# A change to a kernel

A Trainium2 kernel in raw Bass. Each change is traced through the code before it is run; then its result is given, and at the end why.

## The inputs

From the reference program:

~~~python
kernel_name = 'mk_dlrm_tower_d1_rec_r8_6b107f'
~~~

The reference program's inputs, by name, type and shape:

~~~text
r_dense_features: float32 [512, 128]
ids: int32 [512, 26]
tbl_0: float32 [125000, 128]
tbl_1: float32 [12500, 128]
tbl_2: float32 [1000, 128]
tbl_3: float32 [12500, 128]
tbl_4: float32 [1000, 128]
tbl_5: float32 [1250, 128]
tbl_6: float32 [1000, 128]
tbl_7: float32 [12500, 128]
tbl_8: float32 [1250, 128]
tbl_9: float32 [1250, 128]
tbl_10: float32 [12500, 128]
tbl_11: float32 [1250, 128]
tbl_12: float32 [1250, 128]
tbl_13: float32 [1000, 128]
tbl_14: float32 [1000, 128]
tbl_15: float32 [1250, 128]
tbl_16: float32 [1250, 128]
tbl_17: float32 [1000, 128]
tbl_18: float32 [1000, 128]
tbl_19: float32 [12500, 128]
tbl_20: float32 [1250, 128]
tbl_21: float32 [12500, 128]
tbl_22: float32 [12500, 128]
tbl_23: float32 [1000, 128]
tbl_24: float32 [1000, 128]
tbl_25: float32 [1250, 128]
W_top1: float32 [607, 512]
b_top1: float32 [512]
W_top2: float32 [512, 256]
b_top2: float32 [256]
W_top3: float32 [256, 1]
~~~

## The kernel

This version passes the check below.

~~~python
from contextlib import ExitStack
import numpy as np
import concourse.bass as bass
from concourse import mybir
F32 = mybir.dt.float32
F32R = mybir.dt.float32r
I32 = mybir.dt.int32
ALU = mybir.AluOpType
ACT = mybir.ActivationFunctionType
P = 128
BATCH, DIM, FIELDS = 512, 128, 26
TILES = BATCH // P
SLOTS = FIELDS + 1
HALF = (SLOTS - 1) // 2
H1, H2 = 512, 256
ONEHOT = [2, 4, 6, 13, 14, 17, 18, 23]
GATHERED = [f for f in range(FIELDS) if f not in ONEHOT]
NOH = len(ONEHOT)
FIXED = 1 + NOH
OH_ROWS = 1000
OH_PART = 125
OH_CH = OH_ROWS // OH_PART
DVE_CH = [OH_CH - 1 - j % 2 for j in range(NOH)]
GROUP = [4, 3, 3, 3, 3, 2]
GROUPS = len(GROUP)
GROUP_AT = [sum(GROUP[:i]) for i in range(GROUPS + 1)]
assert GROUP_AT[-1] == len(GATHERED) and GROUPS % 2 == 0 and GROUPS == NOH - 2 and SLOTS % 2 == 1
NEAR = SLOTS - HALF
ZCH = 3
ZF = SLOTS // ZCH
ZK = ZF * HALF
ETS = SLOTS + 1
BLK = 32
QUADS = P // BLK
NT1, NT2 = H1 // P, H2 // P
def slot_fields():
    return [0] + [1 + f for f in ONEHOT] + [1 + f for f in GATHERED]
def w1_pair_rows():
    of = slot_fields()
    rows = []
    for f in range(SLOTS):
        for step in range(1, HALF + 1):
            a, b = sorted((of[f], of[(f + step) % SLOTS]))
            if a == 0:
                rows.append(DIM + b - 1)
            else:
                i, j = a - 1, b - 1
                rows.append(DIM + FIELDS + i * FIELDS - i * (i + 1) // 2 + j - i - 1)
    return rows
def dlrm_tower(nc, ids, ids_oh, dense_t, oh_tables, tables, w1_pairs, w1_dense, w2, w3, b1, b2, ident, rows, out):
    ctx = ExitStack()
    with ctx:
        def sb(name, shape, dt=F32):
            return ctx.enter_context(nc.sbuf_tensor(name, shape, dt))
        def psum(name, shape):
            return ctx.enter_context(nc.psum_tensor(name, shape, F32))
        def sem(name):
            return ctx.enter_context(nc.semaphore(name))
        ids_sb = sb("ids_sb", [P, TILES * FIELDS], I32)
        ids_bc = sb("ids_bc", [OH_PART, NOH, BATCH], I32)
        ident_sb = sb("ident_sb", [P, P])
        rows_sb = sb("rows_sb", [OH_PART, 2 * OH_CH + 1])
        raw = sb("raw", [OH_PART, 2, OH_CH * DIM])
        hi = sb("hi", [OH_PART, 2, OH_CH, DIM], F32R)
        lo = sb("lo", [OH_PART, 2, OH_CH, DIM], F32R)
        onehot = sb("onehot", [OH_PART, 2, OH_CH, BATCH], F32R)
        dist = sb("dist", [OH_PART, BATCH])
        fixed = sb("fixed", [P, FIXED, BATCH])
        got = sb("got", [P, len(GATHERED), DIM])
        vecs = sb("vecs", [P, P, ETS])
        zfull = sb("zfull", [P, SLOTS + HALF, BLK])
        pairs = sb("pairs", [P, SLOTS, HALF])
        zt = sb("zt", [ZK, ZCH, P])
        w1p_sb = sb("w1p_sb", [ZK, ZCH, H1])
        w1d_sb = sb("w1d_sb", [P, 2, H1])
        w1s_sb = sb("w1s_sb", [P, H1])
        w2_sb = sb("w2_sb", [P, NT1, H2])
        w3_sb = sb("w3_sb", [P, NT2])
        b1_sb = sb("b1_sb", [P, NT1])
        b2_sb = sb("b2_sb", [P, NT2])
        h1 = sb("h1", [P, NT1, P])
        h2 = sb("h2", [P, NT2, BATCH])
        y_sb = sb("y_sb", [P, TILES])
        turn_ps = [psum(f"turn_ps{i}", [P, 512]) for i in range(2)]
        gram_ps = psum("gram_ps", [P, BLK, BLK])
        zt_ps = psum("zt_ps", [P, 512])
        h1_ps = [psum(f"h1_ps{i}", [P, 512]) for i in range(2)]
        h2_ps = psum("h2_ps", [P, 512])
        h2_at = [h2_ps[:, 0:P], h1_ps[0][:, 0:P]]
        y_ps = zt_ps[:, ZCH * P:ZCH * P + TILES]
        ids_in = sem("ids_in")
        rows_in = sem("rows_in")
        bc_in = [sem(f"bc_in{j}") for j in range(NOH)]
        table_in = [sem(f"table_in{i}") for i in range(2)]
        ident_in = sem("ident_in")
        dense_in = sem("dense_in")
        weights_in = sem("weights_in")
        gathered = [sem(f"gathered{i}") for i in range(GROUPS)]
        hi_ready = sem("hi_ready")
        lo_ready = sem("lo_ready")
        oh_dve = sem("oh_dve")
        dist_ready = sem("dist_ready")
        oh_act = sem("oh_act")
        looked_up = sem("looked_up")
        fixed_ready = sem("fixed_ready")
        turned = sem("turned")
        vecs_fixed = sem("vecs_fixed")
        vecs_moved = sem("vecs_moved")
        gram_cleared = sem("gram_cleared")
        gram_done = sem("gram_done")
        z_ready = sem("z_ready")
        near_ready = sem("near_ready")
        pairs_ready = sem("pairs_ready")
        zt_done = sem("zt_done")
        zt_ready = sem("zt_ready")
        w1_summed = sem("w1_summed")
        h1_done = sem("h1_done")
        h1a_ready = sem("h1a_ready")
        h1b_ready = sem("h1b_ready")
        h2_done = sem("h2_done")
        h2_ready = sem("h2_ready")
        h2_far_ready = sem("h2_far_ready")
        y_done = sem("y_done")
        y_ready = sem("y_ready")
        out_done = sem("out_done")
        def walk(f0, f1):
            z = zfull[:]
            return bass.AP(z.tensor, z.offset + BLK + (BLK + 1) * f0, [z.ap[0], [BLK + 1, f1 - f0], [BLK, HALF]])
        block = ctx.enter_context(nc.Block())
        @block.sync
        def _(sp):
            sp.dma_start(ids_sb[:], ids).then_inc(ids_in, 16)
            for j in range(NOH):
                if j >= 2:
                    sp.wait_ge(lo_ready, j - 1)
                sp.dma_start(ids_bc[:, j, :], ids_oh[j:j + 1, :].to_broadcast([OH_PART, BATCH])).then_inc(bc_in[j], 16)
                if j >= 1:
                    sp.dma_start(raw[:, j % 2, :], oh_tables[j]).then_inc(table_in[j % 2], 16)
                if j == 1:
                    sp.dma_start(ident_sb[:], ident).then_inc(ident_in, 16)
            sp.dma_start(fixed[:, 0, :], dense_t).then_inc(dense_in, 16)
            for there, here in ((w1p_sb, w1_pairs), (w1d_sb, w1_dense), (w2_sb, w2), (w3_sb, w3), (b1_sb, b1), (b2_sb, b2)):
                sp.dma_start(there[:], here).then_inc(weights_in, 16)
            sp.wait_ge(y_ready, 1)
            sp.dma_start(out, y_sb[:]).then_inc(out_done, 16)
            sp.wait_ge(out_done, 16)
        @block.gpsimd
        def _(pool):
            pool.wait_ge(ids_in, 16)
            for t in range(TILES):
                for i in range(GROUPS):
                    if t > 0:
                        pool.wait_ge(turned, GROUPS * (t - 1) + i + 1)
                    for k in range(GROUP_AT[i], GROUP_AT[i + 1]):
                        at = t * FIELDS + GATHERED[k]
                        nc.gpsimd.indirect_dma_start(
                            out=got[:, k, :], out_offset=None, in_=tables[k],
                            in_offset=bass.IndirectOffsetOnAxis(ap=ids_sb[:, at:at + 1], axis=0),
                        ).then_inc(gathered[i], 16)
        @block.scalar
        def _(act):
            act.dma_start(rows_sb[:], rows).then_inc(rows_in, 16)
            act.dma_start(raw[:, 0, :], oh_tables[0]).then_inc(table_in[0], 16)
            def look_up(j):
                if j < NOH:
                    act.wait_ge(table_in[j % 2], 16 * (j // 2 + 1))
                    if j >= 2:
                        act.wait_ge(looked_up, j - 1)
                    nc.scalar.activation(hi[:, j % 2].rearrange("p c d -> p (c d)"), raw[:, j % 2, :],
                                         ACT.Copy).then_inc(hi_ready, 1)
                    act.wait_ge(bc_in[j], 16)
                    act.wait_ge(rows_in, 16)
                    for c in range(DVE_CH[j], OH_CH):
                        n = sum(OH_CH - m for m in DVE_CH[:j]) + c - DVE_CH[j]
                        if n > 0:
                            act.wait_ge(oh_act, n)
                        nc.scalar.activation(dist[:], ids_bc[:, j, :], ACT.Square,
                                             bias=rows_sb[:, OH_CH + c:OH_CH + c + 1]).then_inc(dist_ready, 1)
                        act.wait_ge(dist_ready, n + 1)
                        nc.scalar.activation(onehot[:, j % 2, c, :], dist[:], ACT.Relu,
                                             bias=rows_sb[:, 2 * OH_CH:], scale=-1.0).then_inc(oh_act, 1)
                if j >= 1:
                    act.wait_ge(looked_up, j)
                    nc.scalar.activation(fixed[:, j, :], h1_ps[(j - 1) % 2][:, 0:BATCH],
                                         ACT.Copy).then_inc(fixed_ready, 1)
            def move_group(t, i):
                act.wait_ge(turned, GROUPS * t + i + 1)
                nc.scalar.activation(
                    vecs[:, :, FIXED + GROUP_AT[i]:FIXED + GROUP_AT[i + 1]].rearrange("d b s -> d s b"),
                    turn_ps[i % 2][:, 0:GROUP[i] * P].rearrange("d (s b) -> d s b", s=GROUP[i]),
                    ACT.Copy).then_inc(vecs_moved, 1)
            def move_fixed(t):
                nc.scalar.activation(vecs[:, :, 0:FIXED].rearrange("d b s -> d s b"),
                                     fixed[:, :, bass.ds(t * P, P)], ACT.Copy).then_inc(vecs_fixed, 1)
            def relu_h1a(t):
                act.wait_ge(h1_done, 2 * t + 1)
                if not (isinstance(t, int) and t == 0):
                    act.wait_ge(h2_done, NT2 * t)
                for n in range(NT1 // 2):
                    nc.scalar.activation(h1[:, n, :], h1_ps[0][:, n * P:(n + 1) * P], ACT.Relu,
                                         bias=b1_sb[:, n:n + 1]).then_inc(h1a_ready, 1)
            def relu_h2(t):
                act.wait_ge(h2_done, NT2 * t + 1)
                nc.scalar.activation(h2[:, 0, bass.ds(t * P, P)], h2_at[0], ACT.Relu, bias=b2_sb[:, 0:1]).then_inc(h2_ready, 1)
            def near_pairs(t):
                act.wait_ge(z_ready, 2 * t + 1)
                if not (isinstance(t, int) and t == 0):
                    act.wait_ge(zt_done, t)
                nc.scalar.activation(pairs[:, 0:NEAR, :], walk(0, NEAR), ACT.Copy).then_inc(near_ready, 1)
            for j in range(NOH):
                look_up(j)
                if j >= 2:
                    move_group(0, j - 2)
            act.wait_ge(fixed_ready, NOH - 1)
            act.wait_ge(dense_in, 16)
            nc.scalar.activation(vecs[:, :, 0:NOH].rearrange("d b s -> d s b"), fixed[:, 0:NOH, 0:P],
                                 ACT.Copy).then_inc(vecs_fixed, 1)
            act.wait_ge(looked_up, NOH)
            last_sum = h1_ps[(NOH - 1) % 2]
            nc.scalar.activation(vecs[:, :, NOH], last_sum[:, 0:P], ACT.Copy).then_inc(vecs_fixed, 1)
            nc.scalar.activation(fixed[:, NOH, :], last_sum[:, 0:BATCH], ACT.Copy).then_inc(fixed_ready, 1)
            act.wait_ge(weights_in, 6 * 16)
            with act.Fori(1, TILES) as t:
                act.wait_ge(gram_done, t)
                move_group(t, 0)
                move_group(t, 1)
                near_pairs(t - 1)
                act.wait_ge(fixed_ready, NOH)
                move_fixed(t)
                for i in range(2, GROUPS - 1):
                    move_group(t, i)
                relu_h1a(t - 1)
                move_group(t, GROUPS - 1)
                relu_h2(t - 1)
            near_pairs(TILES - 1)
            relu_h1a(TILES - 1)
            relu_h2(TILES - 1)
            act.wait_ge(y_done, 1)
            nc.scalar.activation(y_sb[:], y_ps, ACT.Copy).then_inc(y_ready, 1)
        @block.vector
        def _(dve):
            nc.vector.memset(gram_ps[:], 0.0).then_inc(gram_cleared, 1)
            for j in range(NOH):
                dve.wait_ge(bc_in[j], 16)
                dve.wait_ge(rows_in, 16)
                if j >= 2:
                    dve.wait_ge(looked_up, j - 1)
                for c in range(DVE_CH[j]):
                    nc.vector.tensor_scalar(onehot[:, j % 2, c, :], ids_bc[:, j, :], rows_sb[:, c:c + 1], None,
                                            ALU.is_equal).then_inc(oh_dve, 1)
                    if c == 3:
                        dve.wait_ge(hi_ready, j + 1)
                        nc.vector.tensor_tensor(lo[:, j % 2].rearrange("p c d -> p (c d)"), raw[:, j % 2, :],
                                                hi[:, j % 2].rearrange("p c d -> p (c d)"),
                                                ALU.subtract).then_inc(lo_ready, 1)
            dve.wait_ge(weights_in, 6 * 16)
            nc.vector.tensor_tensor(w1s_sb[:], w1d_sb[:, 0, :], w1d_sb[:, 1, :], ALU.add).then_inc(w1_summed, 1)
            def pair_products(t):
                later = not (isinstance(t, int) and t == 0)
                dve.wait_ge(gram_done, t + 1)
                if later:
                    dve.wait_ge(near_ready, t)
                    dve.wait_ge(pairs_ready, t)
                nc.vector.transpose(zfull[:, 0:SLOTS, :], gram_ps[:, :, 0:SLOTS].rearrange("q b g -> q g b")
                                    ).then_inc(z_ready, 1)
                nc.vector.transpose(zfull[:, SLOTS:, :], gram_ps[:, :, 0:HALF].rearrange("q b g -> q g b")
                                    ).then_inc(z_ready, 1)
                dve.wait_ge(z_ready, 2 * t + 2)
                if later:
                    dve.wait_ge(zt_done, t)
                nc.vector.tensor_copy(pairs[:, NEAR:, :], walk(NEAR, SLOTS)).then_inc(pairs_ready, 1)
            def zt_copy(t):
                dve.wait_ge(zt_done, t + 1)
                if not (isinstance(t, int) and t == 0):
                    dve.wait_ge(h1_done, 2 * t)
                nc.vector.tensor_copy(zt[:].rearrange("k c b -> k (c b)"), zt_ps[0:ZK, 0:ZCH * P]
                                      ).then_inc(zt_ready, 1)
            def relu_h1b(t):
                dve.wait_ge(h1_done, 2 * t + 2)
                if not (isinstance(t, int) and t == 0):
                    dve.wait_ge(h2_done, NT2 * t)
                for n in range(NT1 // 2, NT1):
                    m = n - NT1 // 2
                    nc.vector.tensor_scalar(h1[:, n, :], h1_ps[1][:, m * P:(m + 1) * P], b1_sb[:, n:n + 1], 0.0,
                                            ALU.add, ALU.max).then_inc(h1b_ready, 1)
            def relu_h2_far(t):
                dve.wait_ge(h2_done, NT2 * t + 2)
                nc.vector.tensor_scalar(h2[:, 1, bass.ds(t * P, P)], h2_at[1], b2_sb[:, 1:2], 0.0, ALU.add, ALU.max
                                        ).then_inc(h2_far_ready, 1)
            pair_products(0)
            zt_copy(0)
            relu_h1b(0)
            with dve.Fori(1, TILES) as t:
                pair_products(t)
                relu_h2_far(t - 1)
                zt_copy(t)
                relu_h1b(t)
            relu_h2_far(TILES - 1)
        @block.tensor
        def _(pe):
            def look_up(j):
                if j >= 2:
                    pe.wait_ge(fixed_ready, j - 1)
                for c in range(OH_CH):
                    if c < DVE_CH[j]:
                        pe.wait_ge(oh_dve, sum(DVE_CH[:j]) + c + 1)
                    else:
                        pe.wait_ge(oh_act, sum(OH_CH - m for m in DVE_CH[:j]) + c - DVE_CH[j] + 1)
                    if c == 0:
                        pe.wait_ge(hi_ready, j + 1)
                    nc.tensor.matmul(h1_ps[j % 2][:, 0:BATCH], hi[:, j % 2, c, :], onehot[:, j % 2, c, :],
                                     start=(c == 0), stop=False)
                pe.wait_ge(lo_ready, j + 1)
                for c in range(OH_CH):
                    last = nc.tensor.matmul(h1_ps[j % 2][:, 0:BATCH], lo[:, j % 2, c, :], onehot[:, j % 2, c, :],
                                            start=False, stop=(c == OH_CH - 1))
                last.then_inc(looked_up, 1)
            def turn_group(t, i):
                pe.wait_ge(gathered[i], 16 * GROUP[i] * t + 16 * GROUP[i])
                if not (isinstance(t, int) and t == 0 and i < 2):
                    pe.wait_ge(vecs_moved, GROUPS * t + i - 1)
                for k in range(GROUP[i]):
                    last = nc.tensor.transpose(turn_ps[i % 2][:, k * P:(k + 1) * P], got[:, GROUP_AT[i] + k, :],
                                               ident_sb[:])
                last.then_inc(turned, 1)
            def gram(t):
                pe.wait_ge(vecs_fixed, t + 2)
                pe.wait_ge(vecs_moved, GROUPS * t + GROUPS)
                if not (isinstance(t, int) and t == 0):
                    pe.wait_ge(z_ready, 2 * t)
                for b in range(BLK):
                    for j in range(QUADS):
                        v = vecs[:, BLK * j + b, 0:SLOTS]
                        last = nc.tensor.matmul(gram_ps[BLK * j:BLK * j + SLOTS, b, 0:SLOTS], v, v,
                                                start=True, stop=True)
                last.then_inc(gram_done, 1)
            def turn_pairs(t):
                pe.wait_ge(near_ready, t + 1)
                if not (isinstance(t, int) and t == 0):
                    pe.wait_ge(zt_ready, t)
                for c in range(ZCH):
                    if ZF * (c + 1) > NEAR >= ZF * c:
                        pe.wait_ge(pairs_ready, t + 1)
                    last = nc.tensor.transpose(zt_ps[0:ZK, c * P:(c + 1) * P],
                                               pairs[:, ZF * c:ZF * (c + 1), :].rearrange("b f s -> b (f s)"),
                                               ident_sb[:])
                last.then_inc(zt_done, 1)
            def layer1_dense(t):
                for n in range(NT1):
                    bank, col = h1_ps[n // 2], (n % 2) * P
                    if n % 2 == 0 and not (isinstance(t, int) and t == 0):
                        pe.wait_ge(h1a_ready if n == 0 else h1b_ready, NT1 // 2 * t)
                        if n == 0:
                            pe.wait_ge(h2_far_ready, t)
                    nc.tensor.matmul(bank[:, col:col + P], w1s_sb[:, n * P:(n + 1) * P],
                                     fixed[:, 0, bass.ds(t * P, P)], start=(n % 2 == 0), stop=False,
                                     skip_group_check=True)
            def layer1_pairs(t, parts):
                pe.wait_ge(zt_ready, t + 1)
                for n in parts:
                    bank, col = h1_ps[n // 2], (n % 2) * P
                    for c in range(ZCH):
                        last = nc.tensor.matmul(bank[:, col:col + P], w1p_sb[:, c, n * P:(n + 1) * P], zt[:, c, :],
                                                start=False, stop=(c == ZCH - 1), skip_group_check=True)
                    if n % 2 == 1:
                        last.then_inc(h1_done, 1)
            def layer2(t):
                if not (isinstance(t, int) and t == 0):
                    pe.wait_ge(h2_ready, t)
                for m in range(NT2):
                    for n in range(NT1):
                        if m == 0:
                            half = NT1 // 2
                            pe.wait_ge(h1a_ready if n < half else h1b_ready, half * t + n % half + 1)
                        last = nc.tensor.matmul(h2_at[m], w2_sb[:, n, m * P:(m + 1) * P],
                                                h1[:, n, :], start=(n == 0), stop=(n == NT1 - 1))
                    last.then_inc(h2_done, 1)
            def layer3(t):
                pe.wait_ge(h2_ready, t + 1)
                pe.wait_ge(h2_far_ready, t + 1)
                for m in range(NT2):
                    last = nc.tensor.matmul(y_ps[:, t:t + 1], h2[:, m, t * P:(t + 1) * P], w3_sb[:, m:m + 1],
                                            start=(m == 0), stop=(m == NT2 - 1))
                if t == TILES - 1:
                    last.then_inc(y_done, 1)
            early = {1: [(0, 0)], 2: [(0, 1)], 3: [(0, 2)], 4: [(0, 3)], 5: [(0, 4)], 6: [(0, 5), (1, 0)], 7: [(1, 1)]}
            for j in range(NOH):
                look_up(j)
                if j == 0:
                    pe.wait_ge(ident_in, 16)
                for t, i in early.get(j, []):
                    turn_group(t, i)
            pe.wait_ge(gram_cleared, 1)
            gram(0)
            pe.wait_ge(weights_in, 6 * 16)
            pe.wait_ge(w1_summed, 1)
            with pe.Fori(1, TILES) as t:
                turn_group(t, 2)
                turn_pairs(t - 1)
                turn_group(t, 3)
                layer1_dense(t - 1)
                turn_group(t, 4)
                layer1_pairs(t - 1, range(NT1 - 1))
                turn_group(t, 5)
                layer1_pairs(t - 1, [NT1 - 1])
                gram(t)
                layer2(t - 1)
                with pe.If(t < TILES - 1):
                    turn_group(t + 1, 0)
                    turn_group(t + 1, 1)
            turn_pairs(TILES - 1)
            layer1_dense(TILES - 1)
            layer1_pairs(TILES - 1, range(NT1))
            for t in range(TILES - 2):
                layer3(t)
            layer2(TILES - 1)
            layer3(TILES - 2)
            layer3(TILES - 1)
def kernel(**inputs):
    import concourse.bacc as bacc
    from concourse.bass_utils import run_bass_kernel_spmd
    a = {k: np.asarray(v) for k, v in inputs.items()}
    ids = a["ids"]
    w1 = a["W_top1"]
    row_of = (OH_CH * np.arange(OH_PART)[:, None] + np.arange(OH_CH)[None, :]).astype(np.float32)
    rows = np.concatenate([row_of, -row_of, np.ones((OH_PART, 1), np.float32)], axis=1)
    arrays = {
        "ids": ids.reshape(P, TILES * FIELDS),
        "ids_oh": np.stack([ids[:, f].reshape(P, TILES).T.reshape(BATCH) for f in ONEHOT]),
        "dense_t": a["r_dense_features"].reshape(P, TILES, DIM).transpose(2, 1, 0).reshape(DIM, BATCH),
        "oh_tables": np.stack([a[f"tbl_{f}"].reshape(OH_PART, OH_CH * DIM) for f in ONEHOT]),
        "w1_pairs": w1[w1_pair_rows()].reshape(ZCH, ZK, H1).transpose(1, 0, 2),
        "w1_dense": np.stack([w1[:DIM], w1[-DIM:]], axis=1),
        "w2": a["W_top2"].reshape(NT1, P, H2).transpose(1, 0, 2),
        "w3": a["W_top3"].reshape(NT2, P).T,
        "b1": a["b_top1"].reshape(NT1, P).T,
        "b2": a["b_top2"].reshape(NT2, P).T,
        "ident": np.eye(P, dtype=np.float32),
        "rows": rows,
    }
    for f in GATHERED:
        arrays[f"tbl_{f}"] = a[f"tbl_{f}"]
    arrays = {k: np.ascontiguousarray(v) for k, v in arrays.items()}
    nc = bacc.Bacc("TRN2", target_bir_lowering=False, num_devices=1)
    d = {k: nc.dram_tensor(k, v.shape, mybir.dt.from_np(v.dtype), kind="ExternalInput").ap()
         for k, v in arrays.items()}
    y = nc.dram_tensor("y", (BATCH, 1), F32, kind="ExternalOutput").ap()
    dlrm_tower(nc, d["ids"], d["ids_oh"], d["dense_t"], [d["oh_tables"][j] for j in range(NOH)],
               [d[f"tbl_{f}"] for f in GATHERED], d["w1_pairs"], d["w1_dense"], d["w2"], d["w3"],
               d["b1"], d["b2"], d["ident"], d["rows"], y.rearrange("(p t) o -> p (t o)", t=TILES))
    r = run_bass_kernel_spmd(nc, [arrays], core_ids=[0])
    return r.results[0]["y"]
~~~

## The check

Each version is built for the chip and then run in the instruction-level simulator with its race detector on. The run must end, and the outputs must be finite and agree with the reference within bounds. A version can fail by a data race, a semaphore race, a deadlock, NaN or inf, wrong values, a read of memory that it has not written, or a refusal by the build. The simulator fills memory that was never written with NaN and refuses most reads of bytes that still belong to an earlier tile.

## Change 1, to the kernel above

~~~diff
--- before.py
+++ after.py
@@ -11,7 +11,6 @@
 BATCH, DIM, FIELDS = 512, 128, 26
 TILES = BATCH // P
 SLOTS = FIELDS + 1
-HALF = (SLOTS - 1) // 2
 H1, H2 = 512, 256
 ONEHOT = [2, 4, 6, 13, 14, 17, 18, 23]
 GATHERED = [f for f in range(FIELDS) if f not in ONEHOT]
@@ -24,11 +23,24 @@
 GROUP = [4, 3, 3, 3, 3, 2]
 GROUPS = len(GROUP)
 GROUP_AT = [sum(GROUP[:i]) for i in range(GROUPS + 1)]
-assert GROUP_AT[-1] == len(GATHERED) and GROUPS % 2 == 0 and GROUPS == NOH - 2 and SLOTS % 2 == 1
-NEAR = SLOTS - HALF
+LATE_GROUPS = 2
+EARLY_GROUPS = GROUPS - LATE_GROUPS
+EARLY = FIXED + GROUP_AT[EARLY_GROUPS]
+LATE = SLOTS - EARLY
+HALF = EARLY // 2
+LATE_HALF = (LATE - 1) // 2
 ZCH = 3
-ZF = SLOTS // ZCH
-ZK = ZF * HALF
+ZK = HALF * HALF
+ZB = HALF * (HALF - 1)
+ZL = LATE * EARLY
+ZC = ZL + LATE * LATE_HALF
+assert GROUP_AT[-1] == len(GATHERED) and GROUPS % 2 == 0 and GROUPS == NOH - 2
+assert EARLY % 2 == 0 and LATE % 2 == 1 and ZC <= ZK <= P
+Z_WRAP = EARLY
+Z_LATE = Z_WRAP + HALF - 1
+Z_LATE_WRAP = Z_LATE + LATE
+Z_ROWS = Z_LATE_WRAP + LATE_HALF
+Z_STEPS = 4
 ETS = SLOTS + 1
 BLK = 32
 QUADS = P // BLK
@@ -36,16 +48,23 @@
 def slot_fields():
     return [0] + [1 + f for f in ONEHOT] + [1 + f for f in GATHERED]
 def w1_pair_rows():
+    chunks = [
+        [(f, f + step) for f in range(HALF) for step in range(1, HALF + 1)],
+        [(f, (f + step) % EARLY) for f in range(HALF, EARLY) for step in range(1, HALF)],
+        [(EARLY + k, f) for k in range(LATE) for f in range(EARLY)]
+        + [(EARLY + k, EARLY + (k + step) % LATE) for k in range(LATE) for step in range(1, LATE_HALF + 1)],
+    ]
     of = slot_fields()
     rows = []
-    for f in range(SLOTS):
-        for step in range(1, HALF + 1):
-            a, b = sorted((of[f], of[(f + step) % SLOTS]))
+    for chunk in chunks:
+        rows.append([])
+        for f, g in chunk:
+            a, b = sorted((of[f], of[g]))
             if a == 0:
-                rows.append(DIM + b - 1)
+                rows[-1].append(DIM + b - 1)
             else:
                 i, j = a - 1, b - 1
-                rows.append(DIM + FIELDS + i * FIELDS - i * (i + 1) // 2 + j - i - 1)
+                rows[-1].append(DIM + FIELDS + i * FIELDS - i * (i + 1) // 2 + j - i - 1)
     return rows
 def dlrm_tower(nc, ids, ids_oh, dense_t, oh_tables, tables, w1_pairs, w1_dense, w2, w3, b1, b2, ident, rows, out):
     ctx = ExitStack()
@@ -68,8 +87,8 @@
         fixed = sb("fixed", [P, FIXED, BATCH])
         got = sb("got", [P, len(GATHERED), DIM])
         vecs = sb("vecs", [P, P, ETS])
-        zfull = sb("zfull", [P, SLOTS + HALF, BLK])
-        pairs = sb("pairs", [P, SLOTS, HALF])
+        zfull = sb("zfull", [P, Z_ROWS, BLK])
+        pairs = sb("pairs", [P, ZCH, ZK])
         zt = sb("zt", [ZK, ZCH, P])
         w1p_sb = sb("w1p_sb", [ZK, ZCH, H1])
         w1d_sb = sb("w1d_sb", [P, 2, H1])
@@ -109,8 +128,9 @@
         gram_cleared = sem("gram_cleared")
         gram_done = sem("gram_done")
         z_ready = sem("z_ready")
-        near_ready = sem("near_ready")
-        pairs_ready = sem("pairs_ready")
+        pairs_padded = sem("pairs_padded")
+        pairs_act = sem("pairs_act")
+        pairs_dve = sem("pairs_dve")
         zt_done = sem("zt_done")
         zt_ready = sem("zt_ready")
         w1_summed = sem("w1_summed")
@@ -123,9 +143,13 @@
         y_done = sem("y_done")
         y_ready = sem("y_ready")
         out_done = sem("out_done")
-        def walk(f0, f1):
+        def walk(row, slot, count, steps):
             z = zfull[:]
-            return bass.AP(z.tensor, z.offset + BLK + (BLK + 1) * f0, [z.ap[0], [BLK + 1, f1 - f0], [BLK, HALF]])
+            return bass.AP(z.tensor, z.offset + BLK * row + slot, [z.ap[0], [BLK + 1, count], [BLK, steps]])
+        chunk0 = pairs[:, 0, :].rearrange("b (f s) -> b f s", s=HALF), walk(1, 0, HALF, HALF)
+        chunk1 = pairs[:, 1, 0:ZB].rearrange("b (f s) -> b f s", s=HALF - 1), walk(HALF + 1, HALF, HALF, HALF - 1)
+        late_early = pairs[:, 2, 0:ZL].rearrange("b (k f) -> b k f", f=EARLY), zfull[:, Z_LATE:Z_LATE + LATE, 0:EARLY]
+        late_late = pairs[:, 2, ZL:ZC].rearrange("b (k s) -> b k s", s=LATE_HALF), walk(Z_LATE + 1, EARLY, LATE, LATE_HALF)
         block = ctx.enter_context(nc.Block())
         @block.sync
         def _(sp):
@@ -194,19 +218,18 @@
                                      fixed[:, :, bass.ds(t * P, P)], ACT.Copy).then_inc(vecs_fixed, 1)
             def relu_h1a(t):
                 act.wait_ge(h1_done, 2 * t + 1)
-                if not (isinstance(t, int) and t == 0):
-                    act.wait_ge(h2_done, NT2 * t)
                 for n in range(NT1 // 2):
                     nc.scalar.activation(h1[:, n, :], h1_ps[0][:, n * P:(n + 1) * P], ACT.Relu,
                                          bias=b1_sb[:, n:n + 1]).then_inc(h1a_ready, 1)
             def relu_h2(t):
                 act.wait_ge(h2_done, NT2 * t + 1)
                 nc.scalar.activation(h2[:, 0, bass.ds(t * P, P)], h2_at[0], ACT.Relu, bias=b2_sb[:, 0:1]).then_inc(h2_ready, 1)
-            def near_pairs(t):
-                act.wait_ge(z_ready, 2 * t + 1)
-                if not (isinstance(t, int) and t == 0):
-                    act.wait_ge(zt_done, t)
-                nc.scalar.activation(pairs[:, 0:NEAR, :], walk(0, NEAR), ACT.Copy).then_inc(near_ready, 1)
+            def early_pairs(t):
+                act.wait_ge(z_ready, Z_STEPS * t + 1)
+                nc.scalar.activation(*chunk0, ACT.Copy).then_inc(pairs_act, 1)
+            def late_pairs(t):
+                act.wait_ge(z_ready, Z_STEPS * t + 3)
+                nc.scalar.activation(*late_early, ACT.Copy).then_inc(pairs_act, 1)
             for j in range(NOH):
                 look_up(j)
                 if j >= 2:
@@ -220,19 +243,33 @@
             nc.scalar.activation(vecs[:, :, NOH], last_sum[:, 0:P], ACT.Copy).then_inc(vecs_fixed, 1)
             nc.scalar.activation(fixed[:, NOH, :], last_sum[:, 0:BATCH], ACT.Copy).then_inc(fixed_ready, 1)
             act.wait_ge(weights_in, 6 * 16)
-            with act.Fori(1, TILES) as t:
+            act.wait_ge(fixed_ready, NOH)
+            with act.Fori(1, TILES - 1) as t:
                 act.wait_ge(gram_done, t)
                 move_group(t, 0)
                 move_group(t, 1)
-                near_pairs(t - 1)
-                act.wait_ge(fixed_ready, NOH)
+                early_pairs(t - 1)
+                late_pairs(t - 1)
                 move_fixed(t)
                 for i in range(2, GROUPS - 1):
                     move_group(t, i)
                 relu_h1a(t - 1)
                 move_group(t, GROUPS - 1)
                 relu_h2(t - 1)
-            near_pairs(TILES - 1)
+            act.wait_ge(gram_done, TILES - 1)
+            move_group(TILES - 1, 0)
+            move_group(TILES - 1, 1)
+            early_pairs(TILES - 2)
+            late_pairs(TILES - 2)
+            move_fixed(TILES - 1)
+            for i in range(2, EARLY_GROUPS):
+                move_group(TILES - 1, i)
+            relu_h1a(TILES - 2)
+            for i in range(EARLY_GROUPS, GROUPS):
+                move_group(TILES - 1, i)
+            early_pairs(TILES - 1)
+            relu_h2(TILES - 2)
+            late_pairs(TILES - 1)
             relu_h1a(TILES - 1)
             relu_h2(TILES - 1)
             act.wait_ge(y_done, 1)
@@ -240,6 +277,8 @@
         @block.vector
         def _(dve):
             nc.vector.memset(gram_ps[:], 0.0).then_inc(gram_cleared, 1)
+            nc.vector.memset(pairs[:, 1, ZB:], 0.0).then_inc(pairs_padded, 1)
+            nc.vector.memset(pairs[:, 2, ZC:], 0.0).then_inc(pairs_padded, 1)
             for j in range(NOH):
                 dve.wait_ge(bc_in[j], 16)
                 dve.wait_ge(rows_in, 16)
@@ -255,22 +294,30 @@
                                                 ALU.subtract).then_inc(lo_ready, 1)
             dve.wait_ge(weights_in, 6 * 16)
             nc.vector.tensor_tensor(w1s_sb[:], w1d_sb[:, 0, :], w1d_sb[:, 1, :], ALU.add).then_inc(w1_summed, 1)
-            def pair_products(t):
-                later = not (isinstance(t, int) and t == 0)
+            def turn_gram(rows, g0, g1):
+                nc.vector.transpose(zfull[:, rows:rows + g1 - g0, :], gram_ps[:, :, g0:g1].rearrange("q b g -> q g b")
+                                    ).then_inc(z_ready, 1)
+            def early_products(t):
                 dve.wait_ge(gram_done, t + 1)
-                if later:
-                    dve.wait_ge(near_ready, t)
-                    dve.wait_ge(pairs_ready, t)
-                nc.vector.transpose(zfull[:, 0:SLOTS, :], gram_ps[:, :, 0:SLOTS].rearrange("q b g -> q g b")
-                                    ).then_inc(z_ready, 1)
-                nc.vector.transpose(zfull[:, SLOTS:, :], gram_ps[:, :, 0:HALF].rearrange("q b g -> q g b")
-                                    ).then_inc(z_ready, 1)
-                dve.wait_ge(z_ready, 2 * t + 2)
-                if later:
-                    dve.wait_ge(zt_done, t)
-                nc.vector.tensor_copy(pairs[:, NEAR:, :], walk(NEAR, SLOTS)).then_inc(pairs_ready, 1)
+                if not (isinstance(t, int) and t == 0):
+                    dve.wait_ge(pairs_act, 2 * t)
+                    dve.wait_ge(pairs_dve, 2 * t)
+                    dve.wait_ge(zt_done, 2 * t)
+                turn_gram(0, 0, EARLY)
+                turn_gram(Z_WRAP, 0, HALF - 1)
+            def late_products(t):
+                if isinstance(t, int) and t == TILES - 1:
+                    dve.wait_ge(gram_done, TILES + 1)
+                turn_gram(Z_LATE, EARLY, SLOTS)
+                turn_gram(Z_LATE_WRAP, EARLY, EARLY + LATE_HALF)
+            def early_pairs(t):
+                dve.wait_ge(z_ready, Z_STEPS * t + 2)
+                nc.vector.tensor_copy(*chunk1).then_inc(pairs_dve, 1)
+            def late_pairs(t):
+                dve.wait_ge(z_ready, Z_STEPS * t + 4)
+                nc.vector.tensor_copy(*late_late).then_inc(pairs_dve, 1)
             def zt_copy(t):
-                dve.wait_ge(zt_done, t + 1)
+                dve.wait_ge(zt_done, 2 * t + 2)
                 if not (isinstance(t, int) and t == 0):
                     dve.wait_ge(h1_done, 2 * t)
                 nc.vector.tensor_copy(zt[:].rearrange("k c b -> k (c b)"), zt_ps[0:ZK, 0:ZCH * P]
@@ -287,14 +334,31 @@
                 dve.wait_ge(h2_done, NT2 * t + 2)
                 nc.vector.tensor_scalar(h2[:, 1, bass.ds(t * P, P)], h2_at[1], b2_sb[:, 1:2], 0.0, ALU.add, ALU.max
                                         ).then_inc(h2_far_ready, 1)
-            pair_products(0)
+            early_products(0)
+            late_products(0)
+            early_pairs(0)
+            late_pairs(0)
             zt_copy(0)
             relu_h1b(0)
-            with dve.Fori(1, TILES) as t:
-                pair_products(t)
+            with dve.Fori(1, TILES - 1) as t:
+                early_products(t)
+                late_products(t)
+                early_pairs(t)
+                late_pairs(t)
                 relu_h2_far(t - 1)
                 zt_copy(t)
                 relu_h1b(t)
+            early_products(TILES - 1)
+            early_pairs(TILES - 1)
+            relu_h2_far(TILES - 2)
+            dve.wait_ge(zt_done, 2 * TILES - 1)
+            dve.wait_ge(h1_done, 2 * (TILES - 1))
+            nc.vector.tensor_copy(zt[:, 0:2, :].rearrange("k c b -> k (c b)"), zt_ps[0:ZK, 0:2 * P]).then_inc(zt_ready, 1)
+            late_products(TILES - 1)
+            late_pairs(TILES - 1)
+            dve.wait_ge(zt_done, 2 * TILES)
+            nc.vector.tensor_copy(zt[:, 2, :], zt_ps[0:ZK, 2 * P:3 * P]).then_inc(zt_ready, 1)
+            relu_h1b(TILES - 1)
             relu_h2_far(TILES - 1)
         @block.tensor
         def _(pe):
@@ -323,50 +387,43 @@
                     last = nc.tensor.transpose(turn_ps[i % 2][:, k * P:(k + 1) * P], got[:, GROUP_AT[i] + k, :],
                                                ident_sb[:])
                 last.then_inc(turned, 1)
-            def gram(t):
+            def gram(slots, columns):
+                for b in range(BLK):
+                    for j in range(QUADS):
+                        last = nc.tensor.matmul(gram_ps[BLK * j:BLK * j + slots, b, columns[0]:columns[1]],
+                                                vecs[:, BLK * j + b, 0:slots],
+                                                vecs[:, BLK * j + b, columns[0]:columns[1]], start=True, stop=True)
+                last.then_inc(gram_done, 1)
+            def whole_gram(t):
                 pe.wait_ge(vecs_fixed, t + 2)
                 pe.wait_ge(vecs_moved, GROUPS * t + GROUPS)
                 if not (isinstance(t, int) and t == 0):
-                    pe.wait_ge(z_ready, 2 * t)
-                for b in range(BLK):
-                    for j in range(QUADS):
-                        v = vecs[:, BLK * j + b, 0:SLOTS]
-                        last = nc.tensor.matmul(gram_ps[BLK * j:BLK * j + SLOTS, b, 0:SLOTS], v, v,
-                                                start=True, stop=True)
-                last.then_inc(gram_done, 1)
-            def turn_pairs(t):
-                pe.wait_ge(near_ready, t + 1)
-                if not (isinstance(t, int) and t == 0):
-                    pe.wait_ge(zt_ready, t)
-                for c in range(ZCH):
-                    if ZF * (c + 1) > NEAR >= ZF * c:
-                        pe.wait_ge(pairs_ready, t + 1)
-                    last = nc.tensor.transpose(zt_ps[0:ZK, c * P:(c + 1) * P],
-                                               pairs[:, ZF * c:ZF * (c + 1), :].rearrange("b f s -> b (f s)"),
-                                               ident_sb[:])
-                last.then_inc(zt_done, 1)
+                    pe.wait_ge(z_ready, Z_STEPS * t)
+                gram(SLOTS, (0, SLOTS))
+            def turn_pairs(t, chunks):
+                for c in chunks:
+                    pe.wait_ge(pairs_act if c == 0 else pairs_dve, 2 * t + 1 if c < 2 else 2 * t + 2)
+                    if c == 2:
+                        pe.wait_ge(pairs_act, 2 * t + 2)
+                    last = nc.tensor.transpose(zt_ps[0:ZK, c * P:(c + 1) * P], pairs[:, c, :], ident_sb[:])
+                    if c > 0:
+                        last.then_inc(zt_done, 1)
             def layer1_dense(t):
                 for n in range(NT1):
                     bank, col = h1_ps[n // 2], (n % 2) * P
-                    if n % 2 == 0 and not (isinstance(t, int) and t == 0):
-                        pe.wait_ge(h1a_ready if n == 0 else h1b_ready, NT1 // 2 * t)
-                        if n == 0:
-                            pe.wait_ge(h2_far_ready, t)
                     nc.tensor.matmul(bank[:, col:col + P], w1s_sb[:, n * P:(n + 1) * P],
                                      fixed[:, 0, bass.ds(t * P, P)], start=(n % 2 == 0), stop=False,
                                      skip_group_check=True)
-            def layer1_pairs(t, parts):
-                pe.wait_ge(zt_ready, t + 1)
+            def layer1_pairs(t, parts, chunks):
+                pe.wait_ge(zt_ready, t + 2 if isinstance(t, int) and t == TILES - 1 and 2 in chunks else t + 1)
                 for n in parts:
                     bank, col = h1_ps[n // 2], (n % 2) * P
-                    for c in range(ZCH):
+                    for c in chunks:
                         last = nc.tensor.matmul(bank[:, col:col + P], w1p_sb[:, c, n * P:(n + 1) * P], zt[:, c, :],
                                                 start=False, stop=(c == ZCH - 1), skip_group_check=True)
-                    if n % 2 == 1:
+                    if n % 2 == 1 and 2 in chunks:
                         last.then_inc(h1_done, 1)
             def layer2(t):
-                if not (isinstance(t, int) and t == 0):
-                    pe.wait_ge(h2_ready, t)
                 for m in range(NT2):
                     for n in range(NT1):
                         if m == 0:
@@ -375,6 +432,9 @@
                         last = nc.tensor.matmul(h2_at[m], w2_sb[:, n, m * P:(m + 1) * P],
                                                 h1[:, n, :], start=(n == 0), stop=(n == NT1 - 1))
                     last.then_inc(h2_done, 1)
+            def banks_free(t):
+                pe.wait_ge(h2_ready, t + 1)
+                pe.wait_ge(h2_far_ready, t + 1)
             def layer3(t):
                 pe.wait_ge(h2_ready, t + 1)
                 pe.wait_ge(h2_far_ready, t + 1)
@@ -391,26 +451,47 @@
                 for t, i in early.get(j, []):
                     turn_group(t, i)
             pe.wait_ge(gram_cleared, 1)
-            gram(0)
+            pe.wait_ge(pairs_padded, 2)
+            whole_gram(0)
             pe.wait_ge(weights_in, 6 * 16)
             pe.wait_ge(w1_summed, 1)
-            with pe.Fori(1, TILES) as t:
+            pe.wait_ge(fixed_ready, NOH)
+            with pe.Fori(1, TILES - 1) as t:
                 turn_group(t, 2)
-                turn_pairs(t - 1)
+                turn_pairs(t - 1, range(ZCH))
                 turn_group(t, 3)
                 layer1_dense(t - 1)
                 turn_group(t, 4)
-                layer1_pairs(t - 1, range(NT1 - 1))
+                layer1_pairs(t - 1, range(NT1 - 1), range(ZCH))
                 turn_group(t, 5)
-                layer1_pairs(t - 1, [NT1 - 1])
-                gram(t)
+                layer1_pairs(t - 1, [NT1 - 1], range(ZCH))
+                whole_gram(t)
                 layer2(t - 1)
-                with pe.If(t < TILES - 1):
-                    turn_group(t + 1, 0)
-                    turn_group(t + 1, 1)
-            turn_pairs(TILES - 1)
-            layer1_dense(TILES - 1)
-            layer1_pairs(TILES - 1, range(NT1))
+                turn_group(t + 1, 0)
+                turn_group(t + 1, 1)
+                banks_free(t - 1)
+            last_tile = TILES - 1
+            turn_group(last_tile, 2)
+            turn_pairs(last_tile - 1, range(ZCH))
+            layer1_dense(last_tile - 1)
+            layer1_pairs(last_tile - 1, range(NT1 - 1), range(ZCH))
+            turn_group(last_tile, 3)
+            layer1_pairs(last_tile - 1, [NT1 - 1], range(ZCH))
+            pe.wait_ge(vecs_fixed, last_tile + 2)
+            pe.wait_ge(vecs_moved, GROUPS * last_tile + EARLY_GROUPS)
+            pe.wait_ge(z_ready, Z_STEPS * last_tile)
+            gram(EARLY, (0, EARLY))
+            turn_group(last_tile, 4)
+            turn_group(last_tile, 5)
+            layer2(last_tile - 1)
+            pe.wait_ge(vecs_moved, GROUPS * TILES)
+            gram(SLOTS, (EARLY, SLOTS))
+            turn_pairs(last_tile, [0, 1])
+            banks_free(last_tile - 1)
+            layer1_dense(last_tile)
+            layer1_pairs(last_tile, range(NT1), [0, 1])
+            turn_pairs(last_tile, [2])
+            layer1_pairs(last_tile, range(NT1), [2])
             for t in range(TILES - 2):
                 layer3(t)
             layer2(TILES - 1)
@@ -424,12 +505,15 @@
     w1 = a["W_top1"]
     row_of = (OH_CH * np.arange(OH_PART)[:, None] + np.arange(OH_CH)[None, :]).astype(np.float32)
     rows = np.concatenate([row_of, -row_of, np.ones((OH_PART, 1), np.float32)], axis=1)
+    w1_pairs = np.zeros((ZK, ZCH, H1), w1.dtype)
+    for c, chunk in enumerate(w1_pair_rows()):
+        w1_pairs[:len(chunk), c, :] = w1[chunk]
     arrays = {
         "ids": ids.reshape(P, TILES * FIELDS),
         "ids_oh": np.stack([ids[:, f].reshape(P, TILES).T.reshape(BATCH) for f in ONEHOT]),
         "dense_t": a["r_dense_features"].reshape(P, TILES, DIM).transpose(2, 1, 0).reshape(DIM, BATCH),
         "oh_tables": np.stack([a[f"tbl_{f}"].reshape(OH_PART, OH_CH * DIM) for f in ONEHOT]),
-        "w1_pairs": w1[w1_pair_rows()].reshape(ZCH, ZK, H1).transpose(1, 0, 2),
+        "w1_pairs": w1_pairs,
         "w1_dense": np.stack([w1[:DIM], w1[-DIM:]], axis=1),
         "w2": a["W_top2"].reshape(NT1, P, H2).transpose(1, 0, 2),
         "w3": a["W_top3"].reshape(NT2, P).T,
~~~

### Trace

1. The diff in order.
- Constants: `EARLY`, `LATE`, `HALF`, `ZK`, `ZB`, `ZL`, `ZC` and the `Z_*` rows.
- `w1_pair_rows` now gives three chunks.
- `zfull` and `pairs` are reshaped. `pairs_padded`, `pairs_act` and `pairs_dve` replace the old pair semaphores.
- `walk` is generalised, with three of the four views built from it.
- ACT: `relu_h1a` loses its `h2_done` wait, the pair copies are split, and the last tile is peeled.
- DVE: two pad memsets, four transposes per tile, and a peeled last tile with a split `zt` copy.
- PE: `gram` takes slots and columns, `turn_pairs` takes chunks, waits leave `layer1_dense` and `layer2`, `banks_free` is added, and the last tile splits the gram.
- Host: `w1_pairs` is padded with zeros.

2. Numbers. `GROUP_AT = [0,4,7,10,13,16,18]`, so EARLY = 9+13 = 22, LATE = 5, HALF = 11, LATE_HALF = 2. ZK = 121, ZB = 110, ZL = 110, ZC = 120. Pair counts are 121+110+120 = 351 = 27·26/2. The asserts hold, and 121 ≤ 128. Z_WRAP = 22, Z_LATE = 32, Z_LATE_WRAP = 37, Z_ROWS = 39.

3. Do the views match the weight order? The transpose puts gram column g at a `zfull` row and the quadrant slot at the inner index. `walk(1,0,11,11)` reads row f+step at slot f, with highest row 21. `walk(12,11,11,10)` reaches row 12+10+9 = 31, the wrap row for g = 9, and (21+10)%22 = 9. `late_early` reads rows 32..36 at slots 0..21. `walk(33,22,5,2)` reaches row 38, which is g = 23, and (4+2)%5 = 1 gives slot 23. All four agree with `chunks`.

4. Are the padded columns written? Chunk 1 has 110..120 and chunk 2 has column 120; both memsets cover them. PE waits `pairs_padded` 2 before any `turn_pairs`. The weight rows there are zero. `zt_ps` uses 384 columns plus 4 for `y_ps`, inside 512.

5. Does dropping `h2_done` from `relu_h1a` let it overwrite `h1` under layer 2? It waits `h1_done` 2t+1, set by a matmul issued after `layer2(t-1)`. In the tail, `layer2(2)` likewise precedes `layer1_pairs(3, …)`. The Trainium skill's TensorE page says matmuls complete in program order, so layer 2 has finished reading.

6. Does `layer1_dense` overwrite banks still being read? `banks_free(t-1)` waits for `h2_ready` and `h2_far_ready` at t, covering `h2_ps` and `h1_ps[0]`. `layer2` has already waited for every `h1a_ready` and `h1b_ready` of that tile, covering `h1_ps[1]`. Closed.

7. WAR on `pairs` and `zfull`. `early_products(t)` waits `pairs_act` 2t, `pairs_dve` 2t and `zt_done` 2t. For t = 3 each is 6. ACT's copy for tile t waits `z_ready` 4t+1, which comes after those waits. Nothing is left open.

8. Last tile, progress. PE `turn_group(3,2)` needs `vecs_moved` 19, which ACT's move (3,0) gives. The early gram needs `vecs_fixed` 5, `vecs_moved` 22 and `z_ready` 12, all reachable before ACT's later moves. Turns 4 and 5 need 21 and 22. `layer2(2)` needs `relu_h1a(2)` and `relu_h1b(2)`, both fed by `h1_done` 5 and 6. The late gram needs `vecs_moved` 24, and ACT reaches moves (3,4) and (3,5) once the turns finish. `turn_pairs(3,[0,1])` needs `pairs_act` 7 and `pairs_dve` 7, following `z_ready` 13 and 14. `banks_free(2)` needs 3 and 3. No cycle appears.

9. Last tile, `zt_ps`. DVE reads columns 0:256 after `zt_done` 7. PE writes chunk 2 into the same bank only after `layer1_pairs(last_tile, …, [0, 1])` waited `zt_ready` 4, which is that copy's increment. The third column block is read after `zt_done` 8. This bank is ordered both ways.

10. Last tile, `gram_ps`. It is 32·32·4 = 4096 bytes per partition, two banks, with `b` 0..15 in one and 16..31 in the other. Columns 0:22 and 22:27 of each `b` share a bank. `gram(EARLY, (0, EARLY))` raises `gram_done` to 4. DVE's `early_products(3)` waits `gram_done` 4, then transposes columns 0:22 and 0:10 over both banks, raising `z_ready` to 13 and 14. Meanwhile PE runs turns 4 and 5, `layer2(2)`, `pe.wait_ge(vecs_moved, GROUPS * TILES)`, then `gram(SLOTS, (EARLY, SLOTS))`, which writes both banks in all four quadrants. Does anything make that gram wait for `z_ready` 14?

11. Test each route.
- PE's last `z_ready` wait is 12, tile 2's value.
- `vecs_moved` 24 comes from ACT moves (3,4) and (3,5), issued before ACT's `early_pairs(TILES - 1)`, so ACT has not waited for 13 either.
- ACT `relu_h1a(2)` depends only on `h1_done`.
- `layer2(2)` waits `h1b_ready` 6 from DVE's `relu_h1b(2)`, issued before `early_products(3)`.
- `banks_free` and `turn_pairs(3, [0,1])`, which would prove 13 and 14, come after the late gram.

No route remains. The DVE reads and PE writes of the same bank and quadrant are unordered. The bytes differ, but the Trainium skill's PSUM page says a TensorE write and a VectorE read on one bank × quadrant collide even at disjoint columns, and that guarding must be by bank, not address.

12. Other tiles: `whole_gram(t)` waits `z_ready` 4t, after all four transposes, so only the peeled tile is exposed. DVE's late transposes wait `gram_done` 5, so the reverse direction is ordered.

13. Weighing. Indexing, weights, progress and the other buffers hold up. The late gram of tile 3 against the two early transposes lacks an ordering edge. Intervening turns and layer 2 may separate them in time, yet no semaphore does. The forecast is a PSUM bank conflict reported as a data race; the remaining doubt is whether the detector judges by bank and by ordering, since the columns are disjoint.

Verdict before the run: it fails with a data race (chance of passing: 15 in 100).

### Result

The version failed with a data race.

~~~text
PsumBankConflict: PSUM bank conflict (core 0): PE WRITE(gram_ps) and the earlier DVE READ(gram_ps) both use PSUM bank 2, partitions 0-31, and nothing orders them: the earlier instruction is DVE instruction #95 and engine PE is only synchronized with DVE instructions through #93.
Prior Instruction I-717 : DVE StreamTranspose out=[dt.float32@zfull_set+704:[[1248, 128], [1, 320]]] in=[dt.float32@gram_ps_set:[[1024, 128], [1, 10], [32, 32]]]  update:S[z_ready]++1
Current Instruction I-1576 :  PE Matmult wait:S[vecs_moved]>=24 out=[dt.float32@gram_ps_set+22:[[1024, 27], [1, 5]]] in=[dt.float32@vecs_set+22:[[3584, 128], [1, 5]], dt.float32@vecs_set:[[3584, 128], [1, 27]]] start_tensor_calc=True stop_tensor_calc=True tile_size=(128, 32) tile_position=(0, 0) 
  Fi
~~~

## Trying a fix

Steps 10 and 11 found this fault. DVE #95 is the second early transpose of `early_products(3)`, which raises `z_ready` to 14; PE I-1576 opens the late gram behind only `vecs_moved` 24. The missing edge is a PE wait for `Z_STEPS * last_tile + 2`.

~~~diff
--- before.py
+++ after.py
@@ -486,4 +486,5 @@
             layer2(last_tile - 1)
             pe.wait_ge(vecs_moved, GROUPS * TILES)
+            pe.wait_ge(z_ready, Z_STEPS * last_tile + 2)
             gram(SLOTS, (EARLY, SLOTS))
             turn_pairs(last_tile, [0, 1])
~~~

Count 14 arrives only after both early transposes have read `gram_ps`, so the late gram cannot meet them. Those transposes need `gram_done` 4, `pairs_act` 6, `pairs_dve` 6 and `zt_done` 6, all raised without the late gram, so the wait adds no cycle. The increment to 15 needs `gram_done` 5 and is ordered after this wait. The remaining risk is a second fault in the peeled tile that this one hid. Chance of passing: 90 in 100.

The patched version passed the check.

The run confirms that one wait on `z_ready` 14 orders the late gram behind both early transposes, and that no second fault shows in the simulator; the patched version was not run on a chip. The patch cures the fault. It gives up only the overlap of those two transposes with the late gram, an overlap that the shared banks forbid. The split gram, the split `zt` copy and the peeled tile stay.

## Why change 1 failed

The deciding rule is on the Trainium skill's PSUM page: PSUM is guarded by bank × quadrant, so disjoint columns do not excuse a TensorE write from waiting for a VectorE read. Before the change each tile had one gram, guarded from tile 1 on by `pe.wait_ge(z_ready, 2 * t)`. On a chip the page gives `PSUM_COLLISION` and mostly wrong data for the reader if the accesses overlap; whether they would was not run.

The trace in hindsight. Steps 10 and 11 decided it, and both hold. The message settles the doubt left in step 13: the checker judges by bank and by ordering, although the columns are disjoint. The patched version, which adds the one wait and passes, supports the closures of steps 3 to 9 in the simulator.

To carry over. When a PSUM matmul phase is split so that another engine reads the first part early, check that the second part's writes wait for those reads whenever both share a bank and quadrant, even at disjoint columns.
